# A change to a kernel

A Trainium2 kernel in Tile. Each change is traced through the code before it is run; then its result is given, and at the end why.

## The inputs

The reference program's inputs, by name, type and shape:

~~~text
x: float32 [3327, 256]
adj: float32 [3327, 3327]
L0_gnn_W: float32 [256, 256]
L0_gnn_b: float32 [256]
L1_gnn_W_proj: float32 [256, 256]
L1_gnn_b_proj: float32 [256]
L1_gnn_W_gcn: float32 [256, 256]
L1_gnn_b_gcn: float32 [256]
L2_gnn_W: float32 [256, 256]
L3_gnn_W1: float32 [64, 256]
L3_gnn_W2: float32 [64, 64]
L3_gnn_W3: float32 [64, 256]
L3_gnn_U1: float32 [2, 256, 256]
L3_gnn_U2: float32 [2, 256, 256]
L3_gnn_ln_g: float32 [256]
L3_gnn_ln_b: float32 [256]
~~~

## The kernel

This version passes the check below. Parts that the changes do not touch are left out, as marked.

~~~python
import functools
import itertools
import math
from contextlib import ExitStack, nullcontext
import concourse.bass as bass
import concourse.tile as tile
from concourse import mybir
from concourse.masks import make_identity
from concourse._compat import with_exitstack
F32 = mybir.dt.float32
I32 = mybir.dt.int32
I16 = mybir.dt.int16
# ... lines 13 to 18 left out
N = 3327
D = 256
DA = 64
P = 128
T = 26
NP = T * P
LAST = N - (T - 1) * P
LAST_ROWS = slice(0, LAST // 16 * 16), slice(LAST // 16 * 16, LAST)
NC = D // P
H = T // 2
# ... lines 29 to 37 left out
PIECE = 6
TOPK = 700
TOP_P = 0.9
EPS = 1e-5
# ... lines 42 to 72 left out
):
    nc = tc.nc
    const = ctx.enter_context(tc.tile_pool(name="const", bufs=1))
    nodes = ctx.enter_context(tc.tile_pool(name="nodes", bufs=2))
    keys = ctx.enter_context(tc.tile_pool(name="keys", bufs=1))
    slabs = ctx.enter_context(tc.tile_pool(name="slabs", bufs=6))
    ps_tr = ctx.enter_context(tc.tile_pool(name="ps_tr", bufs=2, space=PSUM))
    ps_acc = ctx.enter_context(tc.tile_pool(name="ps_acc", bufs=2, space=PSUM))
    ps_row = ctx.enter_context(tc.tile_pool(name="ps_row", bufs=2, space=PSUM))
    dram = ctx.enter_context(tc.tile_pool(name="dram", bufs=1, space=bass.MemoryType.DRAM))
    ident = const.tile([P, P], F32, name="ident")
# ... lines 84 to 105 left out
    def rsqrt(dst, src, eps=None):
        if eps is not None:
            nc.gpsimd.tensor_scalar(dst, src, eps, None, ALU.add)
            src = dst
        return nc.gpsimd.tensor_tensor(dst, src, minus_half[:, : dst.shape[1]], ALU.pow)
# ... lines 111 to 113 left out
    z_dram = dram.tile([P, T, D], F32, name="z_dram")
# ... lines 115 to 117 left out
    rinv = const.tile([P, T], F32, name="rinv")
# ... lines 119 to 123 left out
    def new_acc(name):
        return ps_acc.tile([P, 512], F32, tag="acc", name=name)
    def one_bank(name):
        return ps_row.tile([P, 2, 512], F32, tag="row", name=name)[:, 0, :]
# ... lines 128 to 135 left out
    def run(steps, at=None):
        for k in steps:
            for what in (at or {}).get(k, ()):
                what()
    def merged(*plans):
        out = {}
        for p in plans:
            for k, v in p.items():
                out.setdefault(k, []).extend(v)
        return out
    last_copied, last_turned, last_exp, last_found, last_scaled, last_key = ([] for _ in range(6))
    def slab_tile(name):
        return slabs.tile([P, PIECE, P], F32, tag="slab", name=name)
# ... lines 149 to 175 left out
        width = rhs.shape[2]
# ... lines 177 to 187 left out
        acc = new_acc()
# ... lines 189 to 199 left out
            made.append(ps_acc.tile([P, 512], F32, tag="acc", name=f"acc_{name}"))
            return made[0]
        for _ in rows_times_steps(acc, e, rhs, pool, name):
# ... lines 203 to 227 left out
        acc = bank(f"pkq_{name}")
# ... lines 229 to 237 left out
        at = slice(m * P, m * P + n)
# ... lines 239 to 251 left out
    def layers_0_to_2(again):
        tag = "b" if again else "a"
        lctx = ExitStack()
        xp = lctx.enter_context(tc.tile_pool(name=f"xp{tag}", bufs=1))
        work = lctx.enter_context(tc.tile_pool(name=f"work{tag}", bufs=2))
        small = lctx.enter_context(tc.tile_pool(name=f"small{tag}", bufs=3))
# ... lines 258 to 284 left out
        ts = xp.tile([P, 4, H, P + 1], F32, name=f"ts{tag}")
        def open_raw():
            return lctx.enter_context(tc.tile_pool(name=f"raw{tag}", bufs=2 if again else 3))
        class Nodes:
            def __init__(self, name, half=P):
                self.tile = new_nodes(name)
                self.rows = self.tile[:, :, :D]
                self.parts = self.tile[:, :, : 2 * half].rearrange(
                    "p (i k) (j f) -> p i k j f", i=2, j=2
                )
# ... lines 295 to 298 left out
            def block(self, i, j, k, n):
                return self.parts[:, i, k, j, :n]
# ... lines 301 to 311 left out
            return ps_acc.tile([P, 512], F32, tag="acc", name=name)
        roots = []
        def measured(name, x2):
            st = small.tile([P, 2, 6], F32, tag="st", name=f"st_{name}")
            mv = small.tile([P, 2, 2], F32, tag="mv", name=f"mv_{name}")
# ... lines 317 to 323 left out
        def normed(name, x2, dst, mv, r, split=False):
# ... lines 325 to 359 left out
            def __init__(self, layer, p, rhs, x2):
                self.layer, self.p, self.rhs = layer, p, rhs
                self.pool = work, "xT", 2
                self.bank = bank
                self.name = f"{tag}{layer}_{p}"
                self.x2 = x2
                if layer:
                    self.measure()
                    self.apply()
                of_first = [self.hidden_turned, self.second] if again else [self.hidden]
                self.stages = [self.turn, *{0: [self.plain], 1: of_first, 3: [self.keys]}[layer]]
# ... lines 371 to 434 left out
        class Feed:
            def __init__(self, layer, order, load_x, change=None, count=None, keep=(), many=lambda p: 1):
                self.layer, self.order, self.load_x, self.many = layer, order, load_x, many
                self.change, self.count, self.keep, self.made = change, count, keep, []
                self.quads, self.ready, self.x2, self.done = {}, {}, {}, [0, 0]
                self.to_count, self.to_add = None, {}
# ... lines 441 to 469 left out
            def adding(self, p, c):
# ... lines 471 to 488 left out
                last = nc.vector.tensor_tensor(s4, a12, s2, ALU.subtract)
# ... lines 490 to 522 left out
            def store(self, n):
                while self.made and self.made[0][0] <= n:
                    _, dst, src = self.made.pop(0)
                    with tc.issue_after(self.loaded.ins):
                        nc.sync.dma_start(dst, src)
        PLACE = {1: (0, 0), 2: (0, P + 1), 5: (0, 2 * P + 2), 4: (1, 3 * P), 7: (1, P), 3: (1, 2 * P), 6: (1, 0)}
        class Product:
            def __init__(self, layer, p, rhs, feed, width=P):
                self.p, self.rhs, self.feed, self.width = p, rhs, feed, width
                self.name = f"{tag}{layer}_{p}"
                self.acc = ps_row.tile([P, 2, 512], F32, tag="row", name=f"acc_{self.name}")
                self.n = 0
            def steps(self, c, first, last):
                quads = dict(zip((1, 2, 3, 4, 5, 6, 7), self.feed.ready[self.p, c]))
                for n, (g, at) in PLACE.items():
                    wide = self.width if n in (1, 2, 5) else P
                    for k in range(first, last):
                        if n in (4, 5, 6, 7):
                            t = ts[:, {5: 0, 6: 1, 7: 2, 4: 3}[n], k, :wide]
                        else:
                            i, j = {1: (0, 0), 2: (1, 0), 3: (1, 1)}[n]
                            t = self.rhs.block(i, j, k, wide)
                        nc.tensor.matmul(
                            self.acc[:, g, at : at + wide], quads[n][:, k - CUTS[c][0], :], t,
                            start=(k == 0 and n in (1, 4)), stop=(k == H - 1 and n in (5, 6)),
                            skip_group_check=True,
                        )
                        yield self.n
                        self.n += 1
# ... lines 552 to 572 left out
        def products(rhs, feed, finish, pair_after, following, counted, begin):
            todo, pair = [], None
            for p in range(H):
# ... lines 576 to 594 left out
                with tc.high_priority() if p == H - 1 else nullcontext():
                    finish(p, x2, y, p3)
                    pair = pair_after(p, x2)
# ... lines 598 to 601 left out
        class Double:
            def __init__(self, layer, p, rhs, feed, w):
                self.p, self.rhs, self.feed, self.w = p, rhs, feed, w
                self.many = min(2, H - p)
                self.width = self.many * P
                self.name = f"{tag}{layer}_{p}"
                accs = [
                    ps_row.tile([P, 2, 512], F32, tag="row", name=f"acc_{self.name}_{i}") for i in range(2)
                ]
                self.acc = {
                    n: accs[b // 2][:, b % 2, i * self.width : (i + 1) * self.width]
                    for n, (b, i) in {2: (0, 0), 1: (0, 1), 4: (1, 0), 5: (1, 1), 6: (2, 0), 3: (2, 1), 7: (3, 0)}.items()
                }
                self.banks = [accs[0][:, b, : 2 * self.width] for b in range(2)]
                self.n = 0
            def steps(self, c, first, last):
                quads = dict(zip((1, 2, 3, 4, 5, 6, 7), self.feed.ready[self.p, c]))
                for n in (1, 2, 5, 4, 6, 3, 7):
                    slab = by_tile(quads[n], self.many)
                    for k in range(first, last):
                        if n in (4, 5, 6, 7):
                            t = ts[:, {5: 0, 6: 1, 7: 2, 4: 3}[n], k, :P]
                        else:
                            i, j = {1: (0, 0), 2: (1, 0), 3: (1, 1)}[n]
                            t = self.rhs.block(i, j, k, P)
                        nc.tensor.matmul(
                            self.acc[n], t, slab[:, :, k - cuts(self.many)[c][0], :],
                            start=(k == 0 and n in (1, 5, 6, 7)), stop=(k == H - 1 and n in (2, 4, 3, 7)),
                            skip_group_check=True,
                        )
                        yield self.n
                        self.n += 1
            def result(self):
                def both(x):
                    return x.to_broadcast([P, 2, self.width])
# ... lines 637 to 700 left out
                lambda name: ps_row.tile([P, 2, 512], F32, tag="row", name=name)[:, 0, :],
# ... lines 702 to 712 left out
        def counter(i):
# ... lines 714 to 731 left out
            def done(p, many=1):
                m = p + i * H
                pc = bank(f"pc_{m}")
                s = sums.pop(p)
                for t in range(many):
                    nc.tensor.matmul(pc[:, t : t + 1], s[:, t, 0, :], ones, start=True, stop=True)
                with tc.high_priority():
                    nc.vector.tensor_copy(counts[:, m : m + many], pc[:, :many])
# ... lines 740 to 892 left out
        else:
# ... lines 894 to 901 left out
            with tc.tile_pool(name="tk", bufs=2) as tk, tc.tile_pool(name="tk1", bufs=1) as tk1:
# ... lines 903 to 926 left out
                        above = small.tile([P, 1], F32, tag="above", name=f"tk_above_{m}")
# ... lines 928 to 941 left out
        h3 = Nodes(f"h3{tag}")
# ... lines 943 to 952 left out
    def layer_3(again, h3, kT0, ksum0, left):
        tag = "b" if again else "a"
        only_exp_and_ln()
        with ExitStack() as lctx:
            big, ep, w3, sm3 = (
                lctx.enter_context(tc.tile_pool(name=f"{n}{tag}", bufs=b))
# ... lines 959 to 961 left out
    def layer_3_in(again, tag, big, ep, w3, sm3, h3, kT0, ksum0, left):
# ... lines 963 to 965 left out
        ts = new_ts(0)
# ... lines 967 to 973 left out
        gs, bs = u1s[:, 0, 0, :], u1s[:, 0, 1, :]
# ... lines 975 to 1007 left out
                    pl = ps_row.tile([P, 2, 512], F32, tag="row", name=f"pl_{name}_{c}")
# ... lines 1009 to 1029 left out
        def exp_of_logits(step, m, kT, e, parts, name=""):
# ... lines 1031 to 1033 left out
        def search_steps(step, m, e, parts, st, dens, alone, last):
            name = f"{tag}{step}_{m}"
            def s(tag, width=1):
                bufs = (6 if tag == "den" else 2) if width < 32 else 1
                return sm3.tile([P, width], F32, tag=tag, name=f"{tag}_{name}", bufs=bufs)
# ... lines 1039 to 1110 left out
        def new_state(step):
            return {
                k: sm3.tile([P, T], F32, tag=f"all_{k}", name=f"all_{k}_{step}", bufs=1)
# ... lines 1114 to 1116 left out
        def failed(step, st):
# ... lines 1118 to 1133 left out
            for k in range(LEVELS + 1):
                f = sm3.tile([1, n], F32, tag=f"flags{k}", name=f"flags{k}_{step}", bufs=1)
# ... lines 1136 to 1139 left out
                levels.append(f)
                n //= 3
            return levels
        def propagated_steps(acc, step, m, xf):
            order = [k for k in range(T) if k % H < H - 1] + [H - 1, T - 1]
            for n, k in enumerate(order):
                j = n % PIECE
                if not j:
                    piece = order[n : n + PIECE]
                    s, at = slab_tile(f"slab3{tag}_{step}_{m}_{n}"), 0
                    for a, b in runs(piece):
                        nc.sync.dma_start(s[:, at : at + b - a, :], adj_t[m, :, a:b, :])
                        at += b - a
                    if m in piece:
                        x = s[:, piece.index(m), :]
                        nc.gpsimd.tensor_tensor(x, x, ident, ALU.add)
# ... lines 1156 to 1167 stand in the diff
            t1, t2, t3, t4 = (ts[:, n, a:b, :] for n in range(4))
            yield nc.vector.tensor_tensor(t1, part(0, 1), part(0, 0), ALU.subtract)
            yield nc.vector.tensor_tensor(t2, part(1, 1), t1, ALU.subtract)
            yield nc.vector.tensor_tensor(t4, part(1, 0), t2, ALU.subtract)
            yield nc.vector.tensor_tensor(t3, part(1, 1), part(0, 1), ALU.subtract)
        def combine(h, ts, a, b):
            run(combining(h, ts, a, b))
        def slab_source(n, p, q, a, b):
            if n in (1, 2, 4):
                i, j = {1: (0, 0), 2: (0, 1), 4: (1, 1)}[n]
                return adj_t[p + i * H : q + i * H, :, j * H + a : j * H + b, :].rearrange("t p k m -> p t k m")
            return s_dram[:, p:q, {5: 0, 6: 1, 7: 2, 3: 3}[n], a:b, :]
        def load_slab(dst, n, p, q, a, b):
            loaded = nc.sync.dma_start(dst, slab_source(n, p, q, a, b))
            if n in (1, 4, 5, 7):
                for t in range(p, q):
                    if a <= t < b and (n in (1, 4) or (t, t) in KEPT_FIRST):
                        x = dst[:, t - p, t - a, :]
                        added.append(nc.gpsimd.tensor_tensor(x, x, ident, ALU.add))
            return loaded
        def right_half(h, ts, n, k):
            if n in (1, 2, 3):
                i, j = {1: (0, 0), 2: (1, 0), 3: (1, 1)}[n]
                return h[:, i * H + k, j * P : (j + 1) * P]
            return ts[:, {5: 0, 6: 1, 7: 2, 4: 3}[n], k, :]
        class Pieces:
            def load(self, phase, s):
                units = self.units(phase)
                per = PIECE // self.many
                x, at = slab_tile(f"slab3{tag}_{self.name}_{phase}_{s}"), 0
                for n, group in itertools.groupby(units[s * per : (s + 1) * per], lambda u: u[0]):
                    for a, b in runs(k for _, k in group):
                        size = self.many * (b - a)
                        part = x[:, at : at + size, :].rearrange("p (t k) m -> p t k m", t=self.many)
                        self.loaded = load_slab(part, n, self.p, self.p + self.many, a, b)
                        for k in range(a, b):
                            self.slabs[phase, n, k] = part[:, :, k - a, :]
                        at += size
            def block(self, phase, at):
                n, k = self.units(phase)[at]
                if (phase, n, k) not in self.slabs:
                    self.load(phase, at // (PIECE // self.many))
                return self.slabs[phase, n, k]
        class FirstPropagation(Pieces):
            def __init__(self, d):
                self.d, self.p = d, 2 * d
# ... lines 1214 to 1220 stand in the diff
                    super().load(phase, s)
            def units(self, phase):
                units = [(n, k) for n in self.phases[phase] for k in range(H)]
                if not self.d and not phase:
                    units.sort(key=lambda u: u[1] == H - 1)
                return units
            def steps(self, phase):
                units = self.units(phase)
                place = {n: i for i, n in enumerate((2, 1, 4, 5) if self.many == 1 and not phase else
                                                    {1: (2, 1), 5: (4, 5)}.get(units[0][0], self.phases[phase]))}
                self.acc = new_acc(f"f{self.name}_{phase}")
# ... lines 1232 to 1238 stand in the diff
            def keep(self, phase):
                def both(x):
                    return x.to_broadcast([P, 2, self.width])
                ns, width = self.phases[phase], self.width
                with tc.high_priority():
                    for k in range(0, len(ns), 2) if ns[0] == 1 or ns[0] == 5 else ():
                        y = w3.tile([P, 2, 2 * P], F32, tag="xf", name=f"y_{self.name}_{phase}_{k}", bufs=3)[:, :, :width]
                        self.ys.append(y)
                        nc.scalar.copy(
                            y, self.acc[:, k * width : (k + 2) * width].rearrange("p (n f) -> p n f", n=2)
                        )
                    for n in ns if ns[0] in (3, 6, 7) else ():
                        (y0, y1), b = (*self.ys, None)[:2], self.acc[:, self.at[n]].rearrange("p (n f) -> p n f", n=1)
                        if n == 6:
                            nc.vector.tensor_tensor(y0[:, 0:1, :], y0[:, 0:1, :], y0[:, 1:2, :], ALU.add)
                            nc.vector.tensor_tensor(y0[:, 1:2, :], y0[:, 1:2, :], b, ALU.add)
                        if n == 6 and y1 is not None:
                            nc.vector.tensor_tensor(y1, y1, both(y0[:, 1:2, :]), ALU.add)
                        elif n == 3:
                            nc.vector.tensor_tensor(y0[:, 1:2, :], y1[:, 1:2, :], b, ALU.add)
                        elif n == 7:
                            nc.vector.tensor_tensor(y1, y1, both(b), ALU.add)
                    if phase and self.phases[phase - 1] == (6,):
# ... lines 1262 to 1314 stand in the diff
                with tc.high_priority():
                    self.xT = transposed(self.xa, w3, f"a_{self.name}")
            def node(self):
                add_nodes(kT1, ksum1, self.xT, self.m, f"1_{self.name}", one_bank)
            def values(self):
                m = self.m
                acc = one_bank(f"u2_{self.name}")
                for c in range(NC):
                    nc.tensor.matmul(
                        acc, self.xT[:, c, :], u2s[:, c].rearrange("p s e -> p (s e)"),
                        start=(c == 0), stop=(c == NC - 1),
                    )
                z = w3.tile([P, D], F32, tag="z", name=f"z0_{self.name}")
                with tc.high_priority():
                    nc.scalar.copy(vs[:, m, :], acc[:, D:])
                    nc.vector.tensor_tensor(z, acc[:, :D], h3[:, m, :], ALU.add)
                nc.sync.dma_start(z_dram[:, m, :], z)
        class PropagationOfFirstStep:
            def __init__(self, m, yT):
                self.m, self.yT = m, yT
            def sums(self):
                m, acc = self.m, one_bank(f"u1_{self.m}")
                for c in range(NC):
                    nc.tensor.matmul(
                        acc, self.yT[:, c, :], u1s[:, c].rearrange("p s e -> p (s e)"),
                        start=(c == 0), stop=(c == NC - 1),
                    )
                rows = w3.tile([P, 2, D], F32, tag="rows", name=f"u1_{m}", bufs=1)
                own = fs[0][:, m, :] if m % H == H - 1 else None
                by = rinv[:, m : m + 1]
                with tc.high_priority():
                    if own is None:
                        nc.scalar.activation(rows.rearrange("p s e -> p (s e)"), acc, AF.Copy, scale=by)
                    else:
                        nc.scalar.activation(own, acc[:, D:], AF.Copy, scale=by)
                        nc.scalar.activation(rows[:, 0, :], acc[:, :D], AF.Copy, scale=by)
                if own is None:
                    nc.sync.dma_start(u_dram[:, m], rows)
                else:
                    nc.sync.dma_start(u_dram[:, m, 0, :], rows[:, 0, :])
        def shares(name, *loads):
            x3 = w3.tile([P, 2, D], F32, tag="rows", name=f"x3_{name}", bufs=1)
            u = w3.tile([P, 2, D], F32, tag="xf", name=f"u_{name}", bufs=3)
            for i, m in loads:
                nc.sync.dma_start(u[:, i, :], u_dram[:, m, 0, :])
                nc.sync.dma_start(x3[:, i, :], x3_dram[:, m, :])
            return x3, u
        def finish3(m, y, rows, name, behind=None, of_pair=None):
            z = w3.tile([P, D], F32, tag="z", name=f"z1_{name}")
            with tc.issue_after(behind.ins) if behind else nullcontext():
                nc.sync.dma_start(z, z_dram[:, m, :])
                x3, u = of_pair or (x[:, 0, :] for x in shares(name, (0, m)))
            nc.gpsimd.tensor_tensor(z, z, u, ALU.add)
            nc.gpsimd.tensor_tensor(z, z, y, ALU.add)
            with tc.high_priority():
                nc.vector.scalar_tensor_tensor(z, rows, rinv[:, m : m + 1], z, ALU.mult, ALU.add)
            st = sm3.tile([P, 6], F32, tag="st3", name=f"st3_{name}")
            nc.vector.bn_stats(st, z)
            mv3 = sm3.tile([P, 2], F32, tag="mv3", name=f"mv3_{name}")
            nc.vector.bn_aggr(mv3, st)
            r = sm3.tile([P, 1], F32, tag="r3", name=f"r3_{name}")
            rsqrt(r, mv3[:, 1:2], EPS)
            if m % H == H - 1:
                nc.gpsimd.tensor_tensor(x3, x3, bs, ALU.add)
                nc.vector.scalar_tensor_tensor(z, z, mv3[:, 0:1], gs, ALU.subtract, ALU.mult)
                nc.vector.scalar_tensor_tensor(z, z, r, x3, ALU.mult, ALU.add)
            else:
                nc.vector.tensor_scalar(z, z, mv3[:, 0:1], r, ALU.subtract, ALU.mult)
                nc.gpsimd.tensor_tensor(z, z, gs, ALU.mult)
                nc.gpsimd.tensor_tensor(z, z, bs, ALU.add)
                nc.gpsimd.tensor_tensor(z, z, x3, ALU.add)
            def store():
                for r in (slice(0, P),) if m < T - 1 else LAST_ROWS:
# ... lines 1388 to 1447 stand in the diff
        def mass(e, t, s):
            nc.vector.scalar_tensor_tensor(junk, e, t, e, ALU.is_ge, ALU.mult, accum_out=s)
# ... lines 1450 to 1456 stand in the diff
                for c in range(NC):
                    nc.tensor.matmul(
                        acc[:, i * P : (i + 1) * P], kq[:, c, i : i + 2].rearrange("p i e -> p (i e)"),
                        xT[:, c, :], start=(c == 0), stop=(c == NC - 1),
                    )
            for i in range(2):
                r = DA * (1 - i)
                nc.scalar.copy(q[r : r + DA, :], acc[r : r + DA, i * P : (i + 1) * P])
            return q
        def redone(step, m, kT, name, evict, scratch):
            e = scratch(f"e_{name}")
            run(logits_steps(kT, queries(step, m, name), e, name, evict))
            return e
        spare = []
        def keep_of_equal(e, t, target, s, name):
            above, tied, n = s("above3"), s("tied3"), s("equal3")
            rank, eq = spare[-1].bitcast(I16)[:, :NP], junk
# ... lines 1474 to 1477 left out
            nc.vector.tensor_tensor(missing, target, above, ALU.subtract)
# ... lines 1479 to 1519 left out
        def if_failed(step, flags, st, kT, then, scratch, at_last):
            def inside(level, i, gen):
# ... lines 1522 to 1524 left out
                with tc.If(n > 0):
                    if level:
                        with tc.tile_pool(name=f"gen{step}", bufs=1) if not gen else nullcontext(gen) as g:
                            for k in range(3):
                                inside(level - 1, 3 * i + k, g)
                        if level == LEVELS:
                            at_last()
                    else:
                        e, den, bad = by_least(step, i, kT, gen, st, scratch)
                        then(i, e, den, f"t{i}")
                        n_bad = nc.values_load(bad)
                        with tc.If(n_bad > 0):
                            then(i, *general(step, i, kT, gen, scratch), f"g{i}")
            inside(LEVELS, 0, None)
        AHEAD = 3
# ... lines 1540 to 1546 stand in the diff
                made[m] = scores(step, m, kT)
                return made[m][2]
            def find(step, m, st):
                return search_steps(step, m, *made[m][:2], st, dens, m == 0, m == T - 1)
            def passes(finder, begun=False):
                if finder is None:
                    return {}
                with tc.issue_after(last_turned[-1].ins) if begun else nullcontext():
                    next(finder)
                def one_more():
                    with tc.issue_after(last_turned[-1].ins):
                        next(finder, None)
                return {0: [one_more], 2: [one_more], 3: [lambda: next(finder, None)]}
            def passes_apart(step, finder, begun=False):
                if finder is None:
                    return {}, {}
                first = passes(finder, begun)[0]
                def second():
                    with tc.issue_after((last_copied if step == 0 else last_scaled)[-1].ins):
# ... lines 1566 to 1568 left out
            firsts, fs = {}, []
            def products_of(n):
                return (OF_LAST_DOUBLE if n // 4 == DOUBLES - 1 else OF_DOUBLE)[n % 4]
            def propagate_first(n, at):
                d, phase = divmod(n, 4)
                x = firsts.setdefault(d, FirstPropagation(d)) if d not in firsts else firsts[d]
                units = len(x.units(phase))
# ... lines 1576 to 1580 left out
            class Rows:
                def __init__(self, step, values):
                    self.step, self.values, self.begun = step, values, {}
                def begin(self, m):
                    if m < T:
                        name = f"a{self.step}_{m}"
                        accs = []
# ... lines 1588 to 1590 left out
                        steps = rows_times_steps(acc, made.pop(m)[0], self.values, w3, name)
                        next(steps)
                        self.begun[m] = steps, accs
                def finish(self, m, at=None):
                    steps, accs = self.begun.pop(m)
# ... lines 1596 to 1626 left out
            rows = Rows(0, h3)
# ... lines 1628 to 1630 left out
            for m in range(T):
                interleaved = m + AHEAD < T and m not in APART
                begun = m > 0 and alone
                plan, later = passes_apart(0, finder, begun) if interleaved else (passes(finder, begun), {})
                plan = merged(plan, left_over)
                if props:
                    plan = merged(plan, {4: [props.pop(0).sums]})
                if m + AHEAD < T and not interleaved:
                    plan = merged(plan, {4: [lambda: next(prepare(0, m + AHEAD, kT0))]})
                alone = not interleaved and m != T - 3 and m + 1 < T
                if alone:
                    plan = merged(plan, {5: [lambda: rows.begin(m + 1)]})
                a = AttentionOfFirstStep(m, rows.finish(m, plan), dens.pop(m), f"{m}")
                if interleaved:
                    left_over = {}
                    steps, n = prepare(0, m + AHEAD, kT0), next(propagated)
                    at = (4, 14, 18, 24, 22) if len(products_of(n)) == 1 else (3, 10, 15, 18, 20)
                    what = a.turn, lambda: next(steps), a.node, a.values, lambda: rows.begin(m + 1)
# ... lines 1649 to 1666 left out
            steps = prepare(1, 0, kT1)
# ... lines 1668 to 1691 left out
        with tc.manual_schedule(engines=PE_ALONE):
            st1 = new_state("1")
            run(find(1, 0, st1))
            firsts[DOUBLES - 1].keep(3)
            due = [p.sums for p in props]
            props.clear()
            second = find(1, ORDER[1], st1)
            def passes_of_second():
                with tc.issue_after(last_exp[-1].ins):
# ... lines 1701 to 1705 left out
            plan = {1: [due[2]], 9: [due[3]]}
            propagate_first(T - 1, merged(whole_run(prepare(1, ORDER[2], kT1), 4), plan))
            run(second)
            finder = find(1, ORDER[2], st1)
            fs.append(new_nodes(f"fs{tag}")[:, :, :D])
            for k in range(0, T, H):
                for a, b in ((k, k + 6), (k + 6, k + H - 1)):
                    nc.scalar.dma_start(fs[0][:, a:b, :], u_dram[:, a:b, 1, :])
            firsts[DOUBLES].keep(1)
            def propagate_second(m, at):
                acc = new_acc(f"f1_{m}")
                run(propagated_steps(acc, 1, m, fs[0]), at)
# ... lines 1718 to 1724 stand in the diff
                plan, later = passes_apart(1, finder) if ahead else (passes(finder), {})
                if i == 0:
                    p, q = props
                    plan, of_next = {4: plan[0]}, {6: [p.sums], 12: [q.sums]}
                acc = rows.finish(m, plan)
                ys[m] = attention_of_second_step(m, acc, dens.pop(m), f"{m}")
                plan = whole_run(prepare(1, ahead, kT1), 7) if ahead else {}
                if i + 1 < T:
                    plan = merged(plan, {20: [lambda: rows.begin(ORDER[i + 1])]}, later)
                else:
                    def last_flags():
                        flags1.extend(failed("1", st1))
                        if not again:
                            nc.vector.scalar_tensor_tensor(
                                redo, most1, float(TOPK), flags0[LEVELS], ALU.is_gt, ALU.add
                            )
                            nc.vector.tensor_tensor(redo, redo, flags1[LEVELS], ALU.add)
                    plan = {4: [last_flags]}
                if i == 0:
                    plan = merged(plan, of_next)
                if i == 1:
# ... lines 1746 to 1783 stand in the diff
        def redo_second(m, e, den, name):
            y = attention_of_second_step(m, rows_times(e, vs, w3, f"a1_{name}"), den, name)
            finish3(m, y, propagate_second(m, {})[:, :D], name)()
        if again:
            spare.append(ep.tile([P, NP], F32, tag="e", name=f"spare{tag}"))
            if_failed(
                1, flags1, st1, kT1, redo_second, lambda name: ep.tile([P, NP], F32, tag="e", name=name), lambda: None
            )
    def all_layers(again):
        with tc.manual_schedule(engines=PE_ALONE):
            lctx, h3, kT0, ksum0, left = layers_0_to_2(again)
            lctx.close()
            if not again:
                nc.vector.tensor_reduce(most, counts, AX.X, ALU.max)
                pm = one_bank("pm")
                nc.tensor.transpose(pm[:1, :P], most, ident)
                nc.vector.tensor_reduce(most1, pm[:1, :P], AX.X, ALU.max)
        layer_3(again, h3, kT0, ksum0, left)
# ... lines 1802 to 1808 left out
def kernel(**inputs):
# ... lines 1810 to 1838 left out
    for name, v in given.items():
        v = _np.ascontiguousarray(v)
        arrays[f"in_{name}_dram"] = v
        args.append(
            nc.dram_tensor(f"in_{name}_dram", v.shape, _mybir.dt.from_np(v.dtype), kind="ExternalInput").ap()
        )
    args.append(nc.dram_tensor("out_0_dram", (N, D), _mybir.dt.float32, kind="ExternalOutput").ap())
# ... lines 1846 to 1849 left out
~~~

## The check

Each version is built for the chip and then run in the instruction-level simulator with its race detector on. The run must end, and the outputs must be finite and agree with the reference within bounds. A version can fail by a data race, a semaphore race, a deadlock, NaN or inf, wrong values, a read of memory that it has not written, or a refusal by the build. The simulator fills memory that was never written with NaN and refuses most reads of bytes that still belong to an earlier tile. Tile gives a tile its slot at its first write; tiles of one tag take their slots in the order in which the code first writes them, while other ready work may be reordered; a deadlock over slots is found when the kernel is built. The race detector takes semaphore waits and drains, with what follows from them, as order. Queue order serves between TensorE's matmuls and transposes, except in the row-tile case below; on another engine it does not order a compute instruction's write after an earlier compute instruction's read, whatever the distance. It also counts as data races, when nothing orders them, two engines on one PSUM bank and 32-partition quadrant, reads included; two matmuls from different row tiles of one tiling mode into one bank and quadrant; and two Pool instructions in which different Q7 cores both read or both write the same 16 partitions, the cores being counted from each operand's start partition. A wait on an engine's compute instruction covers its earlier compute instructions. Most reads of SBUF or PSUM bytes last written under another tensor's name are refused, padding included.

## Change 1, to the kernel above

~~~diff
--- before.py
+++ after.py
@@ -1156,12 +1156,10 @@
                 nc.tensor.matmul(acc[:, :D], s[:, j, :], xf[:, k, :], start=(n == 0), stop=(n == T - 1))
                 yield n
         added = []
-        PHASES = (1, 2, 5, 4), (6, 7, 3)
         OF_DOUBLE = (1, 2), (5, 4), (6, 3), (7,)
         OF_LAST_DOUBLE = (1, 2), (6,), (5, 4), (3, 7)
         OF_SINGLE = (1, 2, 5, 4), (6, 3, 7)
         DOUBLES = H // 2
-        PLACE3 = {2: (0, 0), 1: (0, 1), 4: (0, 2), 5: (0, 3), 6: (1, 0), 7: (1, 1), 3: (1, 2)}
         def combining(h, ts, a, b):
             def part(i, j):
                 return h[:, i * H + a : i * H + b, j * P : (j + 1) * P]
@@ -1214,7 +1212,7 @@
                 self.many = min(2, H - self.p)
                 self.width = self.many * P
                 self.phases = OF_SINGLE if self.many == 1 else OF_LAST_DOUBLE if d == DOUBLES - 1 else OF_DOUBLE
-                self.slabs, self.ys = {}, []
+                self.slabs, self.ys, self.h = {}, [], h3
                 self.name = f"0{tag}_{d}"
             def load(self, phase, s):
                 with tc.issue_after(slabs_behind[-1].ins) if slabs_behind else nullcontext():
@@ -1232,7 +1230,7 @@
                 self.at = {n: slice(c * self.width, (c + 1) * self.width) for n, c in place.items()}
                 for at, (n, k) in enumerate(units):
                     nc.tensor.matmul(
-                        self.acc[:, self.at[n]], right_half(h3, ts, n, k), self.block(phase, at),
+                        self.acc[:, self.at[n]], right_half(self.h, ts, n, k), self.block(phase, at),
                         start=not at, stop=at == len(units) - 1, skip_group_check=True,
                     )
                     yield at
@@ -1262,53 +1260,45 @@
                         y0, y1 = self.ys
                         nc.vector.tensor_tensor(y1, y1, both(y0[:, 1:2, :]), ALU.add)
                 if phase == len(self.phases) - 1:
-                    for i, y in enumerate(self.ys):
-                        for t in range(self.many):
-                            props.append(PropagationOfFirstStep(self.p + t + i * H, y[:, :, t * P : (t + 1) * P]))
-        class PropagatedPair(Pieces):
-            def __init__(self, step, p, h, ts):
-                self.step, self.p, self.h, self.ts = step, p, h, ts
-                self.accs, self.slabs, self.name = {}, {}, f"{step}{tag}_{p}"
-                self.last, self.many = p == H - 1, 1
-            def units(self, phase):
-                return [(n, k) for n in PHASES[phase] for k in range(H)]
+                    self.done()
+            def done(self):
+                for i, y in enumerate(self.ys):
+                    for t in range(self.many):
+                        props.append(PropagationOfFirstStep(self.p + t + i * H, y[:, :, t * P : (t + 1) * P]))
+        class SecondPropagation(FirstPropagation):
+            def __init__(self, d):
+                super().__init__(d)
+                self.p, self.many, self.width, self.phases = 2 * d + 1, 2, 2 * P, OF_DOUBLE
+                self.h, self.name = fs[0], f"1{tag}_{d}"
+                self.last = d == DOUBLES - 1
+            def tiles(self, i):
+                return [self.p + t + i * H for t in range(2)]
+            def done(self):
+                pass
             def steps(self, phase):
+                if not self.last or phase < len(self.phases) - 1:
+                    yield from super().steps(phase)
+                    return
                 units = self.units(phase)
-                place = {**PLACE3, 3: (2, 0)} if self.last else PLACE3
-                last = {place[n][0]: (n, k) for n, k in units}
-                for at, (n, k) in enumerate(units):
-                    bank, c = place[n]
-                    start = bank not in self.accs
-                    if start:
-                        self.accs[bank] = new_acc(f"f{self.name}_{bank}")
-                    nc.tensor.matmul(
-                        self.accs[bank][:, c * P : (c + 1) * P], self.block(phase, at)[:, 0, :],
-                        right_half(self.h, self.ts, n, k),
-                        start=start, stop=last[bank] == (n, k), skip_group_check=True,
-                    )
-                    yield at
-            def half(self):
-                self.y = w3.tile([P, 4, P], F32, tag="xf", name=f"xf_{self.name}", bufs=3)
-                with tc.high_priority():
-                    nc.scalar.copy(self.y.rearrange("p n f -> p (n f)"), self.accs[0])
-            def whole(self):
-                y, b = self.y, self.accs[1].rearrange("p (n f) -> p n f", f=P)
-                def both(x):
-                    return x.to_broadcast([P, 2, P])
-                with tc.high_priority():
-                    nc.vector.tensor_tensor(y[:, 0, :], y[:, 0, :], y[:, 1, :], ALU.add)
-                    nc.vector.tensor_tensor(y[:, 1, :], y[:, 1, :], b[:, 0, :], ALU.add)
-                    nc.vector.tensor_tensor(y[:, 2:4, :], y[:, 2:4, :], both(y[:, 1:2, :]), ALU.add)
-                    if self.last:
-                        nc.vector.tensor_copy(y[:, 1, :], y[:, 3, :])
-                    else:
-                        nc.vector.tensor_tensor(y[:, 1, :], y[:, 3, :], b[:, 2, :], ALU.add)
-                    nc.vector.tensor_tensor(y[:, 2:4, :], y[:, 2:4, :], both(b[:, 1:2, :]), ALU.add)
-                return y.rearrange("p (i j) f -> p i (j f)", i=2)
+                self.sevens = [new_acc(f"f{self.name}_7")[:, :P], one_bank(f"f{self.name}_8")[:, :P]]
+                for t, acc in enumerate(self.sevens):
+                    for at, (n, k) in enumerate(units):
+                        nc.tensor.matmul(
+                            acc, self.block(phase, at)[:, t, :], right_half(self.h, ts, n, k),
+                            start=not at, stop=at == len(units) - 1,
+                        )
+                        yield t * len(units) + at
+            def turned(self, i):
+                acc = one_bank(f"ft{self.name}_{i}")
+                for t in range(2):
+                    for j in range(NC):
+                        at = t * D + j * P
+                        nc.tensor.transpose(acc[:, at : at + P], self.ys[i][:, j, t * P : (t + 1) * P], ident)
+                return [acc[:, t * D : (t + 1) * D] for t in range(2)]
         class AttentionOfFirstStep:
             def __init__(self, m, acc, den, name):
                 self.m, self.name = m, name
-                self.xa = w3.tile([P, D], F32, tag="xa", name=f"xa_{name}")
+                self.xa = w3.tile([P, D], F32, tag="xa", name=f"xa_{name}", bufs=4)
                 with tc.high_priority():
                     nc.scalar.activation(self.xa, acc[:, :D], AF.Copy, scale=den)
             def turn(self):
@@ -1388,60 +1378,60 @@
                     nc.sync.dma_start(out[m * P + r.start : m * P + r.stop, :], z[r, :])
             return store
         ys, stores = {}, []
-        def finish_last(m, y, rows, acc, name, behind, x3, u):
-            z = w3.tile([P, D], F32, tag="z", name=f"z1_{name}")
-            with tc.issue_after(behind.ins):
-                nc.sync.dma_start(z, z_dram[:, m, :])
-            nc.gpsimd.tensor_tensor(z, z, u, ALU.add)
-            nc.gpsimd.tensor_tensor(z, z, y, ALU.add)
-            nc.gpsimd.tensor_tensor(x3, x3, bs, ALU.add)
+        def finish_two(prop, i, sevens=None):
+            ms, name = prop.tiles(i), f"{prop.name}_{i}"
+            zs = []
+            with tc.issue_after(prop.loaded.ins):
+                for m in ms:
+                    zs.append(w3.tile([P, D], F32, tag="z", name=f"z1_{m}"))
+                    nc.sync.dma_start(zs[-1], z_dram[:, m, :])
+                x3s, us = shares(name, *enumerate(ms))
+            for t, m in enumerate(ms):
+                nc.gpsimd.tensor_tensor(zs[t], zs[t], us[:, t, :], ALU.add)
+                nc.gpsimd.tensor_tensor(zs[t], zs[t], ys.pop(m), ALU.add)
             st = sm3.tile([P, 2, 6], F32, tag="st3", name=f"st3_{name}")
-            mv3 = sm3.tile([P, 2], F32, tag="mv3", name=f"mv3_{name}")
-            r = sm3.tile([P, 1], F32, tag="r3", name=f"r3_{name}")
-            by = rinv[:, m : m + 1]
-            with tc.high_priority():
-                nc.vector.scalar_tensor_tensor(z, rows, by, z, ALU.mult, ALU.add)
-                nc.vector.bn_stats(st[:, 0, :], z[:, :P])
-                nc.vector.scalar_tensor_tensor(z[:, P:], acc, by, z[:, P:], ALU.mult, ALU.add)
-                nc.vector.bn_stats(st[:, 1, :], z[:, P:])
-                nc.vector.bn_aggr(mv3, st)
-                nc.vector.tensor_scalar(r, mv3[:, 1:2], EPS, None, ALU.add)
-            rsqrt(r, r)
-            nc.vector.scalar_tensor_tensor(z, z, mv3[:, 0:1], gs, ALU.subtract, ALU.mult)
-            nc.vector.scalar_tensor_tensor(z, z, r, x3, ALU.mult, ALU.add)
-            nc.sync.dma_start(out[m * P : (m + 1) * P, :], z)
-        def finish_pair(p, both, pair):
-            st = sm3.tile([P, 2, 6], F32, tag="st3", name=f"st3_{p}")
-            mv3 = sm3.tile([P, 2, 2], F32, tag="mv3", name=f"mv3_{p}")
-            r = sm3.tile([P, 2], F32, tag="r3", name=f"r3_{p}")
-            zs = []
-            with tc.issue_after(pair.loaded.ins):
-                for i in range(2):
-                    zs.append(w3.tile([P, D], F32, tag="z", name=f"z1_{p + i * H}"))
-                    nc.sync.dma_start(zs[i], z_dram[:, p + i * H, :])
-                x3s, us = shares(f"{p}", (0, p), (1, p + H))
-            for i in range(2):
-                nc.gpsimd.tensor_tensor(zs[i], zs[i], us[:, i, :], ALU.add)
-                nc.gpsimd.tensor_tensor(zs[i], zs[i], ys.pop(p + i * H), ALU.add)
-            for i in range(2):
-                m = p + i * H
-                with tc.high_priority():
-                    nc.vector.scalar_tensor_tensor(zs[i], both[:, i, :], rinv[:, m : m + 1], zs[i], ALU.mult, ALU.add)
-            for i in range(2):
-                nc.vector.bn_stats(st[:, i, :], zs[i])
-                nc.vector.bn_aggr(mv3[:, i, :], st[:, i, :])
-            rsqrt(r, mv3[:, :, 1], EPS)
-            for i in range(2):
-                z, x3, m = zs[i], x3s[:, i, :], p + i * H
-                nc.vector.tensor_scalar(z, z, mv3[:, i, 0:1], r[:, i : i + 1], ALU.subtract, ALU.mult)
-                nc.gpsimd.tensor_tensor(z, z, gs, ALU.mult)
-                nc.gpsimd.tensor_tensor(z, z, bs, ALU.add)
-                nc.gpsimd.tensor_tensor(z, z, x3, ALU.add)
-                def store(m=m, z=z):
-                    nc.sync.dma_start(out[m * P : (m + 1) * P, :], z)
-                stores.append(store)
+            mv3 = sm3.tile([P, 2, 2], F32, tag="mv3", name=f"mv3_{name}")
+            r = sm3.tile([P, 2], F32, tag="r3", name=f"r3_{name}")
+            def rows():
+                for t, (m, row) in enumerate(zip(ms, prop.turned(i))):
+                    with tc.high_priority():
+                        nc.vector.scalar_tensor_tensor(zs[t], row, rinv[:, m : m + 1], zs[t], ALU.mult, ALU.add)
+            def store(m, z):
+                for at in (slice(0, P),) if m < T - 1 else LAST_ROWS:
+                    nc.sync.dma_start(out[m * P + at.start : m * P + at.stop, :], z[at, :])
+            def norms():
+                for t in range(2):
+                    nc.vector.bn_stats(st[:, t, :], zs[t])
+                    nc.vector.bn_aggr(mv3[:, t, :], st[:, t, :])
+                rsqrt(r, mv3[:, :, 1], EPS)
+                for t, m in enumerate(ms):
+                    z, x3 = zs[t], x3s[:, t, :]
+                    nc.vector.tensor_scalar(z, z, mv3[:, t, 0:1], r[:, t : t + 1], ALU.subtract, ALU.mult)
+                    nc.gpsimd.tensor_tensor(z, z, gs, ALU.mult)
+                    nc.gpsimd.tensor_tensor(z, z, bs, ALU.add)
+                    nc.gpsimd.tensor_tensor(z, z, x3, ALU.add)
+                    stores.append(functools.partial(store, m, z))
+            def end():
+                for t in range(2):
+                    nc.gpsimd.tensor_tensor(x3s[:, t, :], x3s[:, t, :], bs, ALU.add)
+                for t, m in enumerate(ms):
+                    z, seven = zs[t], prop.sevens[t].rearrange("p (n f) -> p n f", n=1).to_broadcast([P, 2, P])
+                    mv, by = mv3[:, t, :], r[:, t : t + 1]
+                    with tc.high_priority():
+                        halves_of_z = z.rearrange("p (n f) -> p n f", n=2)
+                        nc.vector.scalar_tensor_tensor(
+                            halves_of_z, seven, rinv[:, m : m + 1], halves_of_z, ALU.mult, ALU.add
+                        )
+                        nc.vector.bn_stats(st[:, t, :], z)
+                        nc.vector.bn_aggr(mv, st[:, t, :])
+                        nc.vector.tensor_scalar(by, mv[:, 1:2], EPS, None, ALU.add)
+                    rsqrt(by, by)
+                    nc.vector.scalar_tensor_tensor(z, z, mv[:, 0:1], gs, ALU.subtract, ALU.mult)
+                    nc.vector.scalar_tensor_tensor(z, z, by, x3s[:, t, :], ALU.mult, ALU.add)
+                    store(m, z)
+            return rows, norms, end
         def attention_of_second_step(m, acc, den, name):
-            y = w3.tile([P, D], F32, tag="xa", name=f"y_{name}")
+            y = w3.tile([P, D], F32, tag="xa", name=f"y_{name}", bufs=4)
             with tc.high_priority():
                 last_scaled.append(nc.scalar.activation(y, acc[:, :D], AF.Copy, scale=den))
             return y
@@ -1450,7 +1440,7 @@
         def queries(step, m, name):
             if step:
                 return qT[:, m * P : (m + 1) * P]
-            q = w3.tile([P, D], F32, tag="xa", name=f"q_{name}")[:, :P]
+            q = w3.tile([P, D], F32, tag="xa", name=f"q_{name}", bufs=4)[:, :P]
             xT = transposed(h3[:, m, :], w3, f"q_{name}")
             acc = one_bank(f"q_{name}")
             for i in range(2):
@@ -1540,7 +1530,7 @@
         EARLY = 4
         LATE = 4
         APART = (2, 6, 11, 16, 21)
-        ORDER = [p + i * H for p in range(H) for i in range(2)]
+        ORDER = [0, H] + [p + t + i * H for p in range(1, H, 2) for i in range(2) for t in range(2)]
         with tc.manual_schedule(engines=PE_ALONE):
             st0, made, dens, props = new_state("0"), {}, {}, []
             def prepare(step, m, kT):
@@ -1718,7 +1708,7 @@
                 return acc
             rows = Rows(1, vs)
             rows.begin(0)
-            flags1 = []
+            flags1, waiting = [], []
             ts = new_ts(1)
             for i, m in enumerate(ORDER):
                 ahead = ORDER[i + AHEAD] if i + AHEAD < T else None
@@ -1746,38 +1736,39 @@
                     with tc.issue_after(last_found[-1].ins):
                         for c in CUTS:
                             combine(fs[0], ts, *c)
-                p, phase = m % H, m // H
-                if p == 0:
+                if i < 2:
                     acc = propagate_second(m, plan)
                     if i == 0:
                         nc.sync.dma_start(gs, ln_g.partition_broadcast(P))
                         nc.sync.dma_start(bs, ln_b.partition_broadcast(P))
                     finish3(m, ys.pop(m), acc[:, :D], f"{m}")()
                 else:
+                    d, phase = divmod(i - 2, 4)
                     if not phase:
-                        pair = PropagatedPair(1, p, fs[0], ts)
-                        def stores_of_last():
-                            with tc.issue_after(pair.loaded.ins):
+                        prop = SecondPropagation(d)
+                        def stores_of_last(prop):
+                            with tc.issue_after(prop.loaded.ins):
                                 while stores:
                                     stores.pop(0)()
-                        plan = merged(plan, {22: [stores_of_last]})
-                    units = H * len(PHASES[phase])
-                    run(pair.steps(phase), {k * units // T: v for k, v in plan.items()})
-                    if not phase:
-                        pair.half()
-                        loaded = pair.loaded
+                    if phase % 2 == 0:
+                        plan = merged(plan, {22: [functools.partial(stores_of_last, prop)]})
+                    if waiting:
+                        plan = merged(plan, {8: [waiting.pop(0)]})
+                    last = i + 1 == T
+                    units = len(prop.units(phase)) * (2 if last else 1)
+                    if last:
+                        ends = finish_two(prop, 1)
+                        plan = merged(plan, {12: [ends[0]]})
+                    run(prop.steps(phase), {int(k * units // T): v for k, v in plan.items()})
+                    if last:
+                        ends[2]()
                     else:
-                        both = pair.whole()
-                        if pair.last:
-                            with tc.issue_after(loaded.ins):
-                                x3s, us = shares(f"{p}", (1, m), (0, p))
-                            finish3(m, ys.pop(m), both[:, 1, :], f"{m}", loaded, (x3s[:, 1, :], us[:, 1, :]))()
-                            finish_last(
-                                p, ys.pop(p), both[:, 0, :], pair.accs[2][:, :P], f"{p}", loaded,
-                                x3s[:, 0, :], us[:, 0, :],
-                            )
-                        else:
-                            finish_pair(p, both, pair)
+                        prop.keep(phase)
+                        if phase >= 2:
+                            def finished(prop, i):
+                                for what in finish_two(prop, i)[:2]:
+                                    what()
+                            waiting.append(functools.partial(finished, prop, phase - 2))
                 finder = find(1, ahead, st1) if ahead else None
             for store in stores:
                 store()
~~~

### Trace

1. Hunks, in order.
 - The PHASES and PLACE3 constants go.
 - FirstPropagation gains `self.h` in place of the literal `h3`.
 - PropagatedPair is replaced by SecondPropagation: two tiles at once, `done()` split out, `sevens` in one ps_acc and one ps_row tile, `turned` in a ps_row bank.
 - Tag "xa" gets bufs=4 in three places.
 - finish_last and finish_pair become finish_two: tags z, rows, xf, st3, mv3, r3.
 - ORDER is regrouped.
 - The main loop gets d/phase, `waiting`, and plan keys scaled by the new unit counts.

2. Order and indices. T=26, H=13, DOUBLES=6. ORDER is 0, 13, then for p=1,3,..,11: p, p+1, p+13, p+14. That is 2+24 entries, each tile once, ending 11, 12, 24, 25. `divmod(i - 2, 4)` gives d 0..5, and `self.p = 2*d+1` is 1..11, so `p + many` is at most 13. The `m == T - 1` in `find` still meets 25 last. ORDER[2] is still 1.

3. Does `super().__init__(d)` leave wrong fields? It sets many from 2d, with OF_LAST_DOUBLE for d=5. The next lines overwrite p, many, width, phases, h and name. `slabs` and `ys` are fresh. `units` for d=0, phase 0 moves k=12 to the back; `load` and `steps` both use that list, so they agree.

4. Arithmetic through `keep` with OF_DOUBLE.
 - Phase (1,2): place gives column 0 to product 2 and column 1 to product 1, so y0=[M2,M1].
 - Phase (5,4): y1=[M4,M5].
 - Phase (6,3): y0[0]+=M1; y0[1]=M1+M6; y1 += that; y0[1]=y1[1]+M3.
 - Phase (7): y1 += M7 in both halves.

 The removed `whole` did the same sums in the same places. y0 is final after phase 2, which is when `finished(prop, 0)` is queued. `done` is a no-op, so nothing enters props.

5. Orientation. The matmul has right_half stationary and the slab moving, giving [feature, 2*P nodes]. `turned` transposes `ys[i][:, j, t*P:(t+1)*P]` into columns t*256+j*128, four blocks filling 512 fp32, exactly one bank. Each transpose result is only overwritten, and the Trainium skill's PSUM page states that packed transposes which accumulate nothing are fine in one bank. Rows come out as [node, feature].

6. The last double, phase 3. The `sevens` matmuls have the slab stationary, giving [node, 128] directly. `turned(1)` at step 12 reads y1 without M7; `end` adds seven times rinv, broadcast to both halves of z. The sum equals the ordinary path. The 13 units at 3 per slab make 5 slabs; the t=1 pass finds them in `self.slabs`, and the tag has six slots, so all five can stay for their second use.

7. ys and xa. Could four slots be too few? Phases 0..3 create A, B, C, D before the run of phase 3. A and B are consumed at step 8 of phase 3, C and D at step 8 of the next phase 0. The next E reuses A's slot. In the last iteration `ys[25]` is set before finish_two pops it. Four suffice.

8. xf, three slots. First writes go y0, y1, u of half 0, u of half 1, next y0. Half 1's u is first written at step 8 of the next phase 0, when y0 has been transposed, so it can reuse y0. The next y0 can take half 0's u, read by Pool long before. In the last iteration u of half 1 comes first, then u of half 0 takes y0's slot after `turned(0)`, which needs no u. No cycle.

9. z and its stores. w3's default bufs stand in left-out lines; take two as the hard case. Half 0's two z tiles get norms in phase 3, but stores run at step 22 of the next phase 0, while half 1's z tiles are written from step 8. The z loads then wait for stores ordered behind the slab load of step 22. That load needs only earlier matmuls. On PE, `turned(1)` holds one ps_row slot meanwhile; `pl` tiles of the prepared logits can still cycle through the other. The printed lines show a stall, not a circle.

10. The last iteration reverses the order: `finish_two(prop, 1)` is called before the run, `finished(prop, 0)` at step 8. "rows" has bufs=1, so x3 of half 0 waits for `end()` of half 1. Does `end()` wait on half 0? It needs `sevens`. From step 8 on, ps_row first writes go `turned(0)` at 8, `turned(1)` at 12, `sevens[1]` from 13. With two z slots, `turned(0)` is not evacuated until `end()` stores z. But `turned(1)` is evacuated by `ends[0]`, whose z tiles were first, so its slot goes to `sevens[1]`. `end()` finishes, z and rows free, half 0 follows. Slab loads, vector and Pool work of half 1 may pass the waiting instructions, since only TensorE appears in the manual schedule by its name. This closes, narrowly.

11. ps_acc, two slots: prop.acc and the accumulator of `rows.finish`; keep frees the first before the next `new_acc`. In the last iteration `sevens[0]` can take the slot that keep has freed.

12. Plan keys. Phases of 26 units keep k unchanged. A phase of 13 maps k to k//2: 7, 8 and 20 become 3, 4 and 10, distinct; the 22 appears only at even phases. The keys of `later` and whole_run are in left-out lines, so a collision there cannot be decided. The last iteration has 26 units: 4, 8 and 12 stay apart.

13. Operands and stores. Vector reads one PSUM tensor per instruction, in1 being z in SBUF; Pool sees only SBUF. `functools` is imported, and `partial(store, m, z)` binds values. Tile 25 stores LAST_ROWS in both paths. u_dram slot 0 is written for every m. Stores of the final half 0 run in the closing loop. SBUF growth is at most a few 1 KiB slots of "xa".

14. Weighing. The riskiest new access is the last iteration's half-0 tiles behind half 1's single "rows" slot and z slots; `plan = merged(plan, {12: [ends[0]]})` closes it by freeing a ps_row slot for `sevens[1]`. The remaining doubt is a build-time slot deadlock there, or a key collision in a 13-unit phase. The forecast is a pass.

Verdict before the run: it passes the check (chance of passing: 70 in 100).

### Result

The version deadlocked.

~~~text
DeadlockException: Deadlock detected!
Tile z1_11_20344 (needed by I-20345, InstDMACopy from kernel.py::1387) is waiting for a slot of tag 'z' of pool 'w3a' (bufs=2); all of that tag's slots are held by z1_24_20289, z1_25_20291.
Tile x3_1a_5_0_20348 (needed by I-20351, InstDMACopy from kernel.py::1350) is waiting for a slot of tag 'rows' of pool 'w3a' (bufs=1); all of that tag's slots are held by x3_1a_5_1_20293.
If the tiles on a line above must be live at the same time, raise bufs= for their tag or give some of them another tag.
  line 1837, in kernel: with _tile.TileContext(nc) as tc:
~~~

## Trying a fix

In the last iteration `finish_two(prop, 1)` first writes z1_24, z1_25 and its x3 (x3_1a_5_1) before `finished(prop, 0)` runs at step 8. So z1_11 finds both slots of "z" taken, and x3_1a_5_0 the only slot of "rows". They come free only in `end()`. Yet `norms` of half 0 stands in the code before `end()`, and both first write tiles of tags "st3", "mv3" and "r3", in code order. Half 1's `bn_stats` thus waits for half 0's, which needs z1_11: a circle, though the message names no tile of "st3". Step 10 overlooked these tags. One order for every tag would undo the crossing. Calling half 1's `finish_two` at step 12, after half 0 and its stores, supplies it without more SBUF; new st3 tags alone would keep the crossing. Earlier doubles already run half 0 first.

~~~diff
--- before.py
+++ after.py
@@ -1758,6 +1758,11 @@
                     units = len(prop.units(phase)) * (2 if last else 1)
                     if last:
-                        ends = finish_two(prop, 1)
-                        plan = merged(plan, {12: [ends[0]]})
+                        ends = []
+                        def begin_half_1(prop, ends):
+                            while stores:
+                                stores.pop(0)()
+                            ends.extend(finish_two(prop, 1))
+                            ends[0]()
+                        plan = merged(plan, {12: [functools.partial(begin_half_1, prop, ends)]})
                     run(prop.steps(phase), {int(k * units // T): v for k, v in plan.items()})
                     if last:
~~~

Half 0 now comes first in z, rows, xf, st3, mv3 and r3, and its stores precede half 1's z loads. `turned(0)` is evacuated without half 1, so `sevens[1]` has a ps_row slot. At step 12 all five slabs of the phase are loaded, and those loads need only earlier matmuls. No tile grows. What remains is a race or a wrong value elsewhere in the new code, which the build's deadlock kept from running. Chance of passing: 77 in 100.

The patched version passed the check.

The run confirms that one order, half 0 before half 1, removes the deadlock; no try isolated the small tags, and the patched version was not run on a chip. It cures the fault and keeps `SecondPropagation`, `sevens` and the new `ORDER`. It gives up the early loads of half 1, whose `finish_two` is now called at key 12 instead of before the matmuls. The closing loop over `stores` now finds the list empty.

## Why change 1 failed

The rule that decides the case is the check's: tiles of one tag are first written in the order in which the code writes them, and reordering of other ready work does not lift that. What counts is the first write, not the place of the `tile` call: `finish_two` makes `st`, `mv3` and `r` for half 1 early, but `end()` writes them late.

Before the change, the last pair called `finish3` for one tile through to its store, and only then `finish_last` for the other. No statistics tile of the second came between the first tile's z and its store.

On a chip. The build stops while the instructions are being ordered, so no program exists and nothing reaches a chip.

The trace in hindsight. Step 10 went wrong. It asked "Does `end()` wait on half 0?" and tested only the PSUM path, ending with "`end()` finishes, z and rows free, half 0 follows". It assumed that half 1's Vector work "may pass the waiting instructions". A list of the first writes for each shared tag, in code order, would have shown half 1 behind half 0. Step 14 repeats the error: a ps_row slot for `sevens[1]` does not let `end()` get ahead of half 0's statistics. It did name a slot deadlock in that place as the remaining doubt.

Step 8 is firmer than the printed code: half 0's u need not take y0's slot, since half 1's u is done with once Pool has added it to z. Step 7 puts the use of A and B at "step 8 of phase 3"; with 13 units key 8 becomes 4, as step 12 says, and only the last double's phase 3, with 26, keeps 8. Step 9's guess of two z slots was right.

To carry over. When a change makes one unit take slots early and finish late around another unit using the same tags, list the first write of every tag they share, the small statistics tiles included, and check that no tile which the first unit has yet to write, and needs before it can free its slots, comes in its tag after a tile whose first write waits, directly or through its data, for one of those slots.
